# A change to a kernel

A Trainium2 kernel in raw Bass. Each change is traced through the code before it is run; then its result is given, and at the end why.

## The inputs

The reference program's inputs, by name, type and shape:

~~~text
x: float32 [2, 1024, 256]
cond_1024: float32 [2, 256]
L0_cond_weight: float32 [1, 256, 256, 1]
L0_ffn_weight: float32 [256, 256]
L0_ffn_aux_weight1: float32 [256, 256]
L0_ffn_aux_weight2: float32 [256, 256]
L0_ffn_bias: float32 [256]
L1_cond_Wq1: float32 [256, 256]
L1_cond_bq1: float32 [256]
L1_cond_Wq2: float32 [256, 256]
L1_cond_bq2: float32 [256]
L1_cond_Wk1: float32 [256, 256]
L1_cond_bk1: float32 [256]
L1_cond_Wk2: float32 [256, 256]
L1_cond_bk2: float32 [256]
L1_cond_Wv: float32 [512, 256]
L1_cond_bv: float32 [256]
L1_cond_alpha: float32 []
L1_ffn_clip_x: float32 [1]
L1_ffn_clip_down: float32 [1]
L1_ffn_w_gate: float32 [704, 256]
L1_ffn_w_up: float32 [704, 256]
L1_ffn_w_down: float32 [256, 704]
~~~

## The kernel

This version passes the check below. Parts that the changes do not touch are left out, as marked.

~~~python
import math
import struct
from contextlib import ExitStack
import concourse.bass as bass
from concourse import mybir
P = 128
B, L, D, I = 2, 1024, 256, 704
DC = D // P
NQ = L // D
TOK = B * L
NT = TOK // P
TPB = L // P
HALF = 512
NH = TOK // HALF
NG = NH
QP = 256
NP = TOK // QP
PPB = L // QP
IF = I // P
IREST = I - IF * P
IC = IF + 1
QMAX = 127.0
MAGIC = 1.5 * 2.0 ** 23
MIX_SCALE = 1.0 / math.sqrt(D)
ATT_SCALE = 1.0 / math.sqrt(D)
F32 = mybir.dt.float32
F32R = mybir.dt.float32r
BF16 = mybir.dt.bfloat16
I8 = mybir.dt.int8
ALU = mybir.AluOpType
ACT = mybir.ActivationFunctionType
X_AXIS = mybir.AxisListType.X
TWO_BF16_ONES = struct.unpack("<f", struct.pack("<I", 0x3F803F80))[0]
assert 2 * IREST == P and DC == 2 and B == 2
def misc_schedule():
    after_scores = {}
    for g in range(1, NG):
        for c in range(DC):
            after_scores[2 * (g - 1) + c] = ("query", g, c)
    after_attend = {4: ("gate", 0), 5: ("gate", 1), 6: ("up", 0)}
    order = [after_scores[0], after_scores[1]]
    for g in range(2, NP):
        order.append(("out", g - 2))
        order += [t[g] for t in (after_scores, after_attend) if g in t]
    at_end = [("out", NP - 2), ("tile", 0), ("up", 1), ("tile", 1)]
    return after_scores, after_attend, at_end, order + at_end
def build_block(nc, x, xT, columns, mix_w, mix_wT, l0_wT, l0_a1, l0_a2, wq1, wq2, wq2T, bq2, wk1, wk2, wk2T, bk2,
                wv, w_gate, w_up, w_down, out):
    after_scores, after_attend, at_end, misc_order = misc_schedule()
    misc_at = {item: n for n, item in enumerate(misc_order)}
    def misc_reads(item):
        return sum(i[0] not in ("query",) for i in misc_order[:misc_at[item] + 1])
    units = [(i, tp * L) for tp in range(B) for i in range(IF)] + [(IF, 0)]
    NU = len(units)
    POOL_UNITS = [2, 4, 6, 8, 9]
    WARM0, WARM1 = 6, 5
    AHEAD = 1
    NMAX = NU - 2
    def units_upto(u, on_pool):
        return sum((v in POOL_UNITS) == on_pool for v in range(u + 1))
    def sums(u):
        return 2 * (u + 1)
    pieces = [(0, 0, "dve", "dve"), (0, 1, "act", "act"), (0, 2, "dve", "pool"), (0, 3, "dve", "pool"),
              (0, 4, "act", "act"), (0, IF, "dve", "dve"),
              (1, 0, "dve", "pool"), (1, 1, "act", "act"), (1, 2, "dve", "pool"), (1, 3, "dve", "pool"),
              (1, 4, "act", "act"), (1, IF, "dve", "pool"),
              (2, 0, "dve", "pool"), (2, 1, "act", "act"), (2, 2, "dve", "pool"), (2, 3, "dve", "pool"),
              (2, 4, "act", "act"),
              (3, 0, "dve", "pool"), (3, 1, "act", "act"), (3, 2, "dve", "pool"), (3, 3, "dve", "pool"),
              (3, 4, "act", "act")]
    def low_half_on(g, k):
        return "dve" if g == NP - 1 and k > 0 else "pool"
    def low_halves(g, k, engine):
        return sum(low_half_on(i, j) == engine for i in range(g + 1) for j in range(4) if (i, j) <= (g, k))
    def rounded_upto(piece, engine):
        return sum(q[2] == engine for q in pieces[:pieces.index(piece) + 1])
    def widened_upto(piece, engine):
        return sum(q[3] == engine for q in pieces[:pieces.index(piece) + 1])
    with ExitStack() as ctx:
        def sb(name, shape, dt, scope=ctx):
            return scope.enter_context(nc.sbuf_tensor(name, shape, dt))
        def sem(name):
            return ctx.enter_context(nc.semaphore(name))
        ident = sb("ident", [P, P], F32)
        identb = sb("identb", [P, P], BF16)
        ones = sb("ones", [P, P], F32)
        cols = sb("cols", [P, 19], F32)
# ... lines 88 to 91 left out
        VW = D + 2
# ... lines 93 to 96 left out
        gateT = sb("gateT", [P, DC, I], BF16)
        upT = sb("upT", [P, DC, I], BF16)
# ... lines 99 to 132 left out
        with ExitStack() as scope:
            wgn = sb("wgn", [P, IC, D], F32, scope)
            wun = sb("wun", [P, IC, D], F32, scope)
            wdn = sb("wdn", [P, DC, I], F32, scope)
            w8g = sb("w8g", [P, IC * D], BF16, scope)
        w8 = [w8g] + [wgn[:, k * IC // 2:(k + 1) * IC // 2, :].bitcast(BF16).rearrange("p a b -> p (a b)")
                      for k in range(2)]
        sb("hold_weights", [P, 2 * IC * D + DC * I + IC * D // 2], F32)
        with ExitStack() as scope:
            xh = sb("xh", [P, B, DC, NQ * D], F32R, scope)
# ... lines 143 to 160 left out
        with ExitStack() as scope:
            hid = sb("hid", [P, IF, TOK], F32, scope)
            hidr = sb("hidr", [P, L], F32, scope)
            hq = sb("hq", [P, IF, TOK], BF16, scope)
            hqr = sb("hqr", [P, L], BF16, scope)
            xq = sb("xq", [P, DC, TOK], BF16, scope)
            xi = sb("xi", [P, DC, TOK], I8, scope)
            hi8 = sb("hi8", [P, IF, TOK], I8, scope)
            hir = sb("hir", [P, L], I8, scope)
            sil = sb("sil", [P, 4, L], F32, scope)
            upc = sb("upc", [P, 2, L], F32, scope)
        ps = ctx.enter_context(nc.psum_tensor("ps", [P, 8, HALF], F32))
        MISC, MAXB = 7, 6
        own_bank = {("out", NP - 2): 2, ("tile", 0): 3, ("tile", 1): MAXB, ("up", 1): 4}
        down_bank = (5, 4)
        def o_bank(g, t):
            return t if g == NP - 1 else 4 + t
        def value_bank(v):
            return (6, 7, 4, 5)[v] if v < 4 else (5, 7, 4)[v % 3]
        def out_bank(n, c, s):
            return 0 if (n, c, s.start) == (NH - 1, DC - 1, D) else DC * n + c
        MIX_BANK = (6, 4)
        AMAX_BANK, HMAX_BANK, WARM_BANK = 1, 5, 7
        rrow = wvf[:, 0:B, :]
        bq2_row, bk2_row = on_s[:, 0, :], on_s[:, 1, :]
        junk_row = spread[:].bitcast(BF16)
# ... lines 187 to 197 left out
        def col(name, i=0, n=1):
            a = cs[name][0] + i
            return small[:, a:a + n]
        def flat(t):
            return t.rearrange("p a b -> p (a b)")
# ... lines 203 to 225 left out
        x1T_ready, x1h_ready, x1l_ready = sem("x1T_ready"), sem("x1h_ready"), sem("x1l_ready")
        q0_ps = sem("q0_ps")
        qh_ready, ql_ready = sem("qh_ready"), sem("ql_ready")
        v_ps, vh_ready, vl_ready = sem("v_ps"), sem("vh_ready"), sem("vl_ready")
        vxc_ready, rcol_ready = sem("vxc_ready"), sem("rcol_ready")
        rrow_ps, rrow_ready = sem("rrow_ps"), sem("rrow_ready")
        misc_ps, misc_used = sem("misc_ps"), sem("misc_used")
        s_ps, kmax_ready, kmaxT_ps = sem("s_ps"), sem("kmax_ready"), sem("kmaxT_ps")
        top_ready, top_ps, d_ready, p_ready = sem("top_ready"), sem("top_ps"), sem("d_ready"), sem("p_ready")
        pth_ready, ptl_ready = sem("pth_ready"), {e: sem(f"ptl_ready_{e}") for e in ("dve", "pool")}
        o_ps, o_ready, rank_ps = sem("o_ps"), sem("o_ready"), sem("rank_ps")
        sige_ready = sem("sige_ready")
        winv_ready, w8_ready = sem("winv_ready"), sem("w8_ready")
        pool_step, dve_step = sem("pool_step"), sem("dve_step")
        am_ready, amT_ps = sem("am_ready"), sem("amT_ps")
        scales_ready = sem("scales_ready")
        ix_ready, xi_dve, xi_act = sem("ix_ready"), sem("xi_dve"), sem("xi_act")
        xq_dve, xq_act, xq_pool = sem("xq_dve"), sem("xq_act"), sem("xq_pool")
        gate_ps, up_ps, sil_ready, upc_ready = sem("gate_ps"), sem("up_ps"), sem("sil_ready"), sem("upc_ready")
        hid_dve, hid_pool = sem("hid_dve"), sem("hid_pool")
        hm_ready, hmT_ps, ih_ready = sem("hm_ready"), sem("hmT_ps"), sem("ih_ready")
        downT_ps, downT_ready = sem("downT_ps"), sem("downT_ready")
        rounded = {e: sem(f"rounded_{e}") for e in ("dve", "act")}
        hq_ready = {e: sem(f"hq_ready_{e}") for e in ("dve", "act", "pool")}
        yT_ps, yT_ready, stored = sem("yT_ps"), sem("yT_ready"), sem("stored")
        def blocks(bank):
            return ps[:, bank, :].rearrange("p (c n) -> p c n", c=DC)
        def x_rows(b, c):
            return x[b].rearrange("(c p q) f -> c p (q f)", p=P, q=NQ)[c]
        def half(n):
            return slice((n % 2) * HALF, (n % 2 + 1) * HALF)
        def hidden(u):
            i, t = units[u]
            return hid[:, i, t:t + L] if i < IF else hidr[:]
        def queries(t, g, k):
            return t[:, 0, k, (g // 2) % 2 * HALF + g % 2 * QP:(g // 2) % 2 * HALF + (g % 2 + 1) * QP]
        def query_group(t, g, c):
            return t[:, 0, c, half(g)]
        def piece_of(full, short, piece):
            n, i = piece[:2]
            s = slice(n * HALF, (n + 1) * HALF)
            return full[:, i, s] if i < IF else short[:, s]
        def x_piece(t, n, c):
            return t[:, c, n * HALF:(n + 1) * HALF]
        def multiplied(u):
            pool_has_it = u in POOL_UNITS
            return hid_pool if pool_has_it else hid_dve, units_upto(u, pool_has_it) + (not pool_has_it)
        block = ctx.enter_context(nc.Block())
        @block.sync
        def _(sp):
            def two_tiles(w):
                return w.rearrange("(c p) n -> p c n", p=P)
# ... lines 278 to 288 left out
            def x_turned(n):
                sp.dma_start(xTs[:, n], xT[n].rearrange("c p t -> p c t")).then_inc(ld_xT[n], 16)
# ... lines 291 to 299 left out
            sp.dma_start(wk1s[:], two_tiles(wk1)).then_inc(ld_k1, 16)
            x_turned(2)
            sp.dma_start(wvf[:], wv.rearrange("(c p) n -> p c n", p=P)).then_inc(ld_v, 16)
            x_turned(3)
            sp.wait_ge(g_ps, 1)
            sp.wait_ge(vec_ps, 1)
            sp.wait_ge(uw_ready, 2 * DC)
            for w, wn in ((w_gate, wgn), (w_up, wun)):
                sp.dma_start(wn[:, 0:IF, :], w[0:IF * P, :].rearrange("(c p) n -> p c n", p=P)).then_inc(ld_ffn, 16)
                for side in range(2):
                    sp.dma_start(wn[side * IREST:(side + 1) * IREST, IF, :], w[IF * P:I, :]).then_inc(ld_ffn, 16)
            sp.dma_start(wdn[:], w_down.rearrange("(c p) n -> p c n", p=P)).then_inc(ld_ffn, 16)
            for n in range(NH - 1):
                for c in range(DC):
                    sp.wait_ge(yT_ready, n * DC + c + 1)
                    sp.dma_start(out[n, c], x1T[:, n, c, :]).then_inc(stored, 16)
            n = NH - 1
            sp.wait_ge(yT_ready, n * DC + 1)
            sp.dma_start(out[n, 0], x1T[:, n, 0, :]).then_inc(stored, 16)
            for k in range(2):
                s = slice(k * D, (k + 1) * D)
                sp.wait_ge(yT_ready, n * DC + 2 + k)
                sp.dma_start(out[n, 1, :, s], x1T[:, n, 1, s]).then_inc(stored, 16)
            sp.wait_ge(stored, 16 * (NH * DC + 1))
        @block.scalar
        def _(act):
            act.dma_start(cols[:], columns).then_inc(ld_cols, 16)
            act.wait_ge(ones_ready, 1)
            act.activation(col("junk"), ones[:, 0:1], ACT.Sqrt)
            def copy(dst, src, ready):
                act.activation(dst, src, ACT.Copy).then_inc(ready, 1)
            def row_norms():
                act.wait_ge(ld_mixT, 16)
                act.activation(flat(wsq), flat(wlT), ACT.Square).then_inc(wsq_ready, 1)
                act.wait_ge(s2_ready, 1)
                act.activation(col("rt", 0, 4), col("s2", 0, 4), ACT.Sqrt).then_inc(rt_ready, 1)
            def x0_hi(h, cs=range(DC)):
                for c in cs:
                    act.wait_ge(ld_x0[h][c], 16)
                    copy(xh[:, 0, c, half(h)], xn[:, 0, c, half(h)], xh_ready)
            def x1_hi(c):
                act.wait_ge(ld_x1[c], 16)
                copy(xh[:, 1, c, :], xn[:, 1, c, :], xh_ready)
            def mixT_hi(b):
                act.wait_ge(ld_cols, 16)
                for i in range(DC):
                    act.wait_ge(wT_ps, b * DC + i + 1)
                    act.activation(wTh[:, b, i, :], ps[:, MIX_BANK[b] + i, 0:D], ACT.Copy,
                                   scale=ycol[:, b * DC + i:b * DC + i + 1]).then_inc(wTh_ready, 1)
            def mixed_hi(n, cs=range(DC)):
                for c in cs:
                    act.wait_ge(ct_ps, n * DC + c + 1)
                    copy(cth[:, n % 2, c, :], ps[:, c, :], cth_ready)
            def layer0_out(n):
                for c in range(DC):
                    act.wait_ge(h_ps, n * DC + c + 1)
                    act.activation(x1T[:, n, c, :], ps[:, 2 + c, :], ACT.Tanh,
                                   bias=cols[:, C_BIAS + c:C_BIAS + c + 1]).then_inc(tanh_ready, 1)
                for c in range(DC):
                    act.wait_ge(x1T_ready, n * DC + c + 1)
                    copy(x1h[:, n // 2, c, half(n)], x1T[:, n, c, :], x1h_ready)
# ... lines 361 to 384 left out
            mixed_hi(3)
            def query_hi(g, c, src):
                act.activation(query_group(xh, g, c), src, ACT.Identity, bias=col("ucol", c)).then_inc(qh_ready, 1)
            layer0_out(2)
            act.wait_ge(za_ready, 3)
# ... lines 390 to 396 left out
            def value_hi(v, bank):
                copy(vh[:, v, 0:D], ps[:, bank, 0:D], vh_ready)
            def softmax(g, between={}):
                for k in range(4):
                    act.wait_ge(d_ready, 4 * g + k + 1)
                    act.activation(prob[:, 2 * k:2 * k + 2, :], prob[:, 2 * k:2 * k + 2, :], ACT.Exp,
                                   scale=ATT_SCALE).then_inc(p_ready, 1)
                    if k == 0 and g >= 2:
                        act.wait_ge(o_ps, 2 * (g - 1))
                    act.wait_ge(p_ready, 4 * g + k + 1)
                    copy(pth[g % 2][:, 2 * k:2 * k + 2, :], prob[:, 2 * k:2 * k + 2, :], pth_ready)
                    if k in between:
                        between[k]()
            def out_hi(item):
                act.wait_ge(misc_ps, misc_at[item] + 1)
                kind, n = item
                g, tiles = (n, 2) if kind == "out" else (NP - 1, 1)
                at_token = g * QP + (0 if kind == "out" else n * P)
                src = ps[:, own_bank.get(item, MISC), 0:tiles * D].rearrange("p (t c q) -> p t c q", t=tiles, c=DC)
                dst = outT[:, :, at_token:at_token + tiles * P].rearrange("p c (t q) -> p c t q", t=tiles)
                copy(dst, src.rearrange("p t c q -> p c t q"), misc_used)
            def extra_read(item):
                act.wait_ge(misc_ps, misc_at[item] + 1)
                if item[0] == "query":
                    query_hi(item[1], item[2], ps[:, MISC, :])
                elif item[0] in ("out", "tile"):
                    out_hi(item)
                else:
                    src = ps[:, own_bank.get(item, MISC), :].bitcast(BF16)
                    kind, c = item
                    act.activation((gateT if kind == "gate" else upT)[:, c, :], src[:, 0:I],
                                   ACT.Copy).then_inc(misc_used, 1)
            for v in range(NT):
                act.wait_ge(v_ps, v + 1)
                value_hi(v, value_bank(v))
            extra_read(after_scores[0])
            def rank_rows():
                act.wait_ge(rrow_ps, 1)
                copy(flat(rrow), ps[:, MISC, :], rrow_ready)
            softmax(0, {1: rank_rows})
            extra_read(after_scores[1])
            softmax(1)
            for g in range(2, NP):
                extra_read(("out", g - 2))
                if g in after_scores:
                    extra_read(after_scores[g])
                softmax(g, {2: lambda: extra_read(after_attend[g])} if g in after_attend else {})
            extra_read(at_end[0])
            act.activation(col("junk"), ones[:, 0:1], ACT.Silu)
            for item in at_end[1:]:
                extra_read(item)
            act.wait_ge(ix_ready, 1)
            act.wait_ge(misc_used, misc_reads(("tile", 1)))
            act.activation(x_piece(xi, 0, 1), x_piece(outT, 0, 1), ACT.Copy, scale=col("ix")).then_inc(xi_act, 1)
            act.wait_ge(xi_act, 1)
            copy(x_piece(xq, 0, 1), x_piece(xi, 0, 1), xq_act)
            act.wait_ge(xi_dve, 2)
            copy(x_piece(xq, 1, 0), x_piece(xi, 1, 0), xq_act)
            act.activation(x_piece(xi, 2, 0), x_piece(outT, 2, 0), ACT.Copy, scale=col("ix")).then_inc(xi_act, 1)
            act.wait_ge(scales_ready, 1)
            def silu(u, s=slice(0, L)):
                act.activation(sil[:, u % 4, s], flat(ps[:, 4 * (u % 2):4 * (u % 2) + 2, :])[:, s], ACT.Silu,
                               scale=gus[:, units[u][0]:units[u][0] + 1]).then_inc(sil_ready, 1)
            def up_copy(u):
                m, up_row = units_upto(u, True) - 1, IC + units[u][0]
                act.wait_ge(up_ps, sums(u))
                if m >= 2:
                    act.wait_ge(hid_pool, m - 1)
                act.activation(upc[:, m % 2, :], flat(ps[:, 4 * (u % 2) + 2:4 * (u % 2) + 4, :]), ACT.Copy,
                               scale=gus[:, up_row:up_row + 1]).then_inc(upc_ready, 1)
            for u in range(NU):
# ... lines 468 to 478 left out
            for c in range(DC):
                act.wait_ge(downT_ps, c + 1)
                copy(downT[:, :, c * P:(c + 1) * P],
                     ps[:, down_bank[c], :].bitcast(BF16)[:, 0:IC * P].rearrange("p (i n) -> p i n", i=IC), downT_ready)
            act.wait_ge(ih_ready, 1)
            for q in pieces:
                if q[2] == "act":
                    act.activation(piece_of(hi8, hir, q), piece_of(hid, hidr, q), ACT.Copy,
                                   scale=col("ih")).then_inc(rounded["act"], 1)
                if q[3] == "act":
# ... lines 489 to 491 left out
        def _(dve):
            steps = [0]
            def link(ins):
                steps[0] += 1
                ins.then_inc(dve_step, 1)
                dve.wait_ge(dve_step, steps[0])
            def low(dst, src, hi, ready):
                dve.tensor_tensor(dst, src, hi.bitcast(F32), ALU.subtract).then_inc(ready, 1)
            dve.memset(gateT[:, 0, 0:HALF].bitcast(F32), TWO_BF16_ONES).then_inc(warm_ready, 1)
            dve.memset(ones[:], 1.0).then_inc(ones_ready, 1)
            dve.wait_ge(ones_ready, 1)
# ... lines 503 to 517 left out
            def row_scales(b):
                for o in range(DC):
                    dve.tensor_scalar(diag[:, b, o, :], ident[:], col("dn", o * B + b), None,
                                      ALU.mult).then_inc(diag_ready, 1)
# ... lines 522 to 526 left out
            def mixT_lo(b):
                for i in range(DC):
                    dve.wait_ge(wTh_ready, b * DC + i + 1)
                    dve.scalar_tensor_tensor(out=wTl[:, b, i, :], in0=ps[:, MIX_BANK[b] + i, 0:D],
                                             scalar=ycol[:, b * DC + i:b * DC + i + 1], in1=wTh[:, b, i, :].bitcast(F32),
                                             op0=ALU.mult, op1=ALU.subtract).then_inc(wTl_ready, 1)
            mixT_lo(0)
            row_scales(1)
            def mixed_lo(n, cs=range(DC)):
                for c in cs:
                    dve.wait_ge(cth_ready, n * DC + c + 1)
                    low(ctl[:, n % 2, c, :], ps[:, c, :], cth[:, n % 2, c, :], ctl_ready)
            def layer0_add(n):
                dve.wait_ge(ld_xT[n], 16)
                for c in range(DC):
                    dve.wait_ge(tanh_ready, n * DC + c + 1)
                    t = x1T[:, n, c, :]
                    dve.scalar_tensor_tensor(out=t, in0=xTs[:, n, c, :], scalar=1.0, in1=t, op0=ALU.mult,
                                             op1=ALU.add, accum_out=col("xs", n * DC + c)).then_inc(x1T_ready, 1)
# ... lines 546 to 592 left out
            def broadcast_softmax():
                dve.wait_ge(ea_ready, B)
                link(dve.tensor_scalar(col("se", 0, 2), col("ea", 0, 2), float(L), None, ALU.mult))
                link(dve.reciprocal(col("re", 0, 2), col("se", 0, 2)))
                link(dve.tensor_tensor(col("re", 0, 2), col("re", 0, 2), col("ea", 0, 2), ALU.mult))
                link(dve.tensor_scalar(col("nap", 0, 2), col("re", 0, 2), scal[:, 0:1], -1.0, ALU.mult, ALU.mult))
                link(dve.tensor_scalar(col("coef", 0, 2), col("nap", 0, 2), float(L), 1.0, ALU.mult, ALU.add))
                dve.wait_ge(sige_ready, 1)
                link(dve.tensor_scalar(col("sg", 0, 2), col("ew", 0, 2), 1.0, None, ALU.add))
                link(dve.reciprocal(col("sg", 0, 2), col("sg", 0, 2)))
                link(dve.tensor_scalar(col("sg127", 0, 2), col("sg", 0, 2), 1.0 / QMAX, None, ALU.mult))
            def rank_one_vectors():
                xs = col("xs", 0, 8).rearrange("p (b h c) -> p b h c", b=B, h=2)
                link(dve.tensor_tensor(col("xsum", 0, 4).rearrange("p (b c) -> p b c", b=B), xs[:, :, 0, :],
                                       xs[:, :, 1, :], ALU.add))
                for b in range(B):
                    into = [col(v, 0, 4).rearrange("p (c b) -> p c b", b=B)[:, :, b] for v in ("vx", "vc")]
                    dve.tensor_scalar(into[0], col("xsum", b * DC, DC), col("nap", b), None,
                                      ALU.mult).then_inc(vxc_ready, 1)
                    dve.tensor_scalar(into[1], cols[:, C_COND + b * DC:C_COND + (b + 1) * DC], col("coef", b), None,
                                      ALU.mult).then_inc(vxc_ready, 1)
            def query_lo(g, c, src):
                dve.wait_ge(qh_ready, g * DC + c + 1)
                dve.scalar_tensor_tensor(out=query_group(xl, g, c), in0=src, scalar=col("ucol", c),
                                         in1=query_group(xh, g, c).bitcast(F32), op0=ALU.add,
                                         op1=ALU.subtract).then_inc(ql_ready, 1)
# ... lines 619 to 624 left out
            def value_lo(v, bank):
                dve.wait_ge(vh_ready, v + 1)
                dve.tensor_scalar(tcol[:, v:v + 1], ps[:, bank, D:D + 1], col("bb0"), None, ALU.add)
                low(vl[:, v, 0:D], ps[:, bank, 0:D], vh[:, v, 0:D], vl_ready)
            def key_max(g, h):
                dve.wait_ge(s_ps, 2 * g + h + 1)
                ins = dve.tensor_reduce(kmax[:, h, :], flat(ps[:, 2 * h:2 * h + 2, :]).rearrange("p (k q) -> p q k", k=4),
                                        X_AXIS, ALU.max)
                if h:
                    link(ins)
                    dve.tensor_tensor(kmax[:, 0, :], kmax[:, 0, :], kmax[:, 1, :], ALU.max).then_inc(kmax_ready, 1)
            def query_max(g):
                t = tcol[:, 2 * g:2 * g + 2]
                dve.wait_ge(kmaxT_ps, g + 1)
                link(dve.tensor_reduce(col("mx", 0, 2), ps[:, MAXB, 0:QP].rearrange("p (t k) -> p t k", t=2), X_AXIS,
                                       ALU.max))
                link(dve.tensor_tensor(col("m2", 0, 2), col("mx", 0, 2), t, ALU.add))
                dve.tensor_tensor(col("nb", 0, 2), col("m2", 0, 2), t, ALU.subtract).then_inc(top_ready, 1)
            def distances(g, between={}):
                dve.wait_ge(top_ps, g + 1)
                link(dve.tensor_copy(qmax, ps[:, MAXB, QP:2 * QP]))
                for k in range(4):
                    if g >= 1:
                        e = low_half_on(g - 1, k)
                        dve.wait_ge(ptl_ready[e], low_halves(g - 1, k, e))
                    dve.tensor_tensor(prob[:, 2 * k:2 * k + 2, :], ps[:, k, :].rearrange("p (k q) -> p k q", k=2),
                                      qmax.unsqueeze(1).broadcast_to([P, 2, QP]), ALU.subtract).then_inc(d_ready, 1)
                    if k in between:
                        between[k]()
            def prob_lo(g):
                for k in range(4):
                    if low_half_on(g, k) == "dve":
                        dve.wait_ge(pth_ready, 4 * g + k + 1)
                        low(ptl[:, g % 2, 2 * k:2 * k + 2, :], prob[:, 2 * k:2 * k + 2, :],
                            pth[g % 2][:, 2 * k:2 * k + 2, :], ptl_ready["dve"])
            def attention_out(g, tiles=(0, 1)):
# ... lines 661 to 667 left out
                for t in tiles:
                    dve.scalar_tensor_tensor(out=on_s[:, t, :], in0=ps[:, o_bank(g, t), 0:D], scalar=col("rl", t),
                                             in1=rrow[:, g // PPB, :], op0=ALU.mult,
                                             op1=ALU.add).then_inc(o_ready, 1)
                dve.wait_ge(o_ready, 2 * g + tiles[-1] + 1)
            def absolute_max(dst, src, axes):
                dve.tensor_reduce(dst, src, axes, ALU.max, apply_absolute_value=True).then_inc(am_ready, 1)
            def out_max(g):
                absolute_max(amax[:, g:g + 1], on_s, mybir.AxisListType.XY)
            def ffn_weight_scales(k, part):
                dve.wait_ge(ld_ffn, 16 * 7)
                wn, at_col, n = ((wgn, 0, IC // 2), (wun, IC, IC // 2), (wdn, 2 * IC, DC // 2))[k]
                s = slice(at_col + part * n, at_col + (part + 1) * n)
                link(dve.tensor_reduce(wmax[:, s], wn[:, part * n:(part + 1) * n, :], X_AXIS, ALU.max,
                                       apply_absolute_value=True))
                link(dve.tensor_scalar(wsc[:, s], wmax[:, s], 1.0 / QMAX, None, ALU.mult))
                dve.reciprocal(winv[:, s], wsc[:, s]).then_inc(winv_ready, 1)
            def extra_lo(item):
                dve.wait_ge(misc_ps, misc_at[item] + 1)
                query_lo(item[1], item[2], ps[:, MISC, :])
            def rank_one_columns():
                dve.wait_ge(rank_ps, 1)
                for c in range(DC):
                    dve.scalar_tensor_tensor(out=col("rcol", c * B, B), in0=col("coef", 0, 2),
                                             scalar=cols[:, C_BV + c:C_BV + c + 1],
                                             in1=ps[:, MISC, 2 * c:2 * c + 2],
                                             op0=ALU.mult, op1=ALU.add).then_inc(rcol_ready, 1)
# ... lines 695 to 722 left out
            prob_lo(NP - 1)
            dve.wait_ge(am_ready, NP - 1)
            dve.wait_ge(misc_ps, misc_at[("out", NP - 2)] + 1)
            absolute_max(on_x[:, 2 * D:2 * D + 1], amax[:, 0:NP - 1], X_AXIS)
            attention_out(NP - 1, (0,))
            absolute_max(on_x[:, 2 * D + 1:], on_s[:, 0, :], X_AXIS)
            attention_out(NP - 1, (1,))
            dve.wait_ge(am_ready, NP + 1)
            absolute_max(col("am"), on_x[:, D:], X_AXIS)
            dve.wait_ge(amT_ps, 1)
# ... lines 733 to 736 left out
            def x_round(n, c):
                dve.tensor_scalar(x_piece(xi, n, c), x_piece(outT, n, c), col("ix"), None,
                                  ALU.mult).then_inc(xi_dve, 1)
            dve.wait_ge(misc_used, misc_reads(("tile", 1)))
            def x_widen(n, c, count):
                dve.wait_ge(xi_dve, count)
                dve.tensor_copy(x_piece(xq, n, c), x_piece(xi, n, c)).then_inc(xq_dve, 1)
# ... lines 744 to 752 left out
            def multiply(u, s=slice(0, L)):
                i, k = units[u][0], u % 2
                dve.scalar_tensor_tensor(out=hidden(u)[:, s], in0=flat(ps[:, 4 * k + 2:4 * k + 4, :])[:, s],
                                         scalar=gus[:, IC + i:IC + i + 1], in1=sil[:, u % 4, s], op0=ALU.mult,
                                         op1=ALU.mult).then_inc(hid_dve, 1)
            maxima_taken = [0]
            def hidden_max(u, n=1):
                i, t = units[u]
                for v in range(u, u + n):
                    dve.wait_ge(*multiplied(v))
                m = maxima_taken[0]
                maxima_taken[0] += 1
                dve.tensor_reduce(hmax[:, m:m + 1], hidden(u) if n == 1 else hid[:, i:i + n, t:t + L],
                                  X_AXIS if n == 1 else mybir.AxisListType.XY, ALU.max,
                                  apply_absolute_value=True).then_inc(hm_ready, 1)
            def unit(u):
                dve.wait_ge(sil_ready, u + 2)
                dve.wait_ge(up_ps, sums(u))
                multiply(u)
# ... lines 772 to 797 left out
            def down_out(n, c, s=slice(0, HALF)):
                t = x1T[:, n, c, s]
                dve.scalar_tensor_tensor(out=t, in0=ps[:, out_bank(n, c, s), s], scalar=col("dsc", c), in1=t,
                                         op0=ALU.mult, op1=ALU.add).then_inc(yT_ready, 1)
            def widen(q):
                dve.wait_ge(rounded[q[2]], rounded_upto(q, q[2]))
                dve.tensor_copy(piece_of(hq, hqr, q), piece_of(hi8, hir, q)).then_inc(hq_ready["dve"], 1)
# ... lines 805 to 829 left out
        def _(pool):
# ... lines 831 to 834 left out
            pool.wait_ge(ident_ready, 1)
            pool.tensor_copy(identb[:], ident[:]).then_inc(ident_ready, 1)
            def x_lo(b, c, s, part):
                pool.wait_ge(xh_ready, part)
                pool.tensor_tensor(xl[:, b, c, s], xn[:, b, c, s], xh[:, b, c, s].bitcast(F32),
                                   ALU.subtract).then_inc(xl_pool, 1)
            steps = [0]
            def link(ins):
                steps[0] += 1
                ins.then_inc(pool_step, 1)
                pool.wait_ge(pool_step, steps[0])
            def x1_lo(n):
                for c in range(DC):
                    pool.wait_ge(x1h_ready, n * DC + c + 1)
                    pool.tensor_tensor(x1l[:, n // 2, c, half(n)], x1T[:, n, c, :],
                                       x1h[:, n // 2, c, half(n)].bitcast(F32), ALU.subtract).then_inc(x1l_ready, 1)
# ... lines 851 to 856 left out
            def ffn_weight(k, rows, n):
                wn = (wgn, wun, wdn)[k]
                pool.wait_ge(winv_ready, 2 * k + rows[0] // n + 1)
                if k == 1:
                    pool.wait_ge(w8_ready, IC)
                for i in rows:
                    j = k * IC + i
# ... lines 864 to 867 left out
                    pool.tensor_scalar(w8[k][:, i * width:(i + 1) * width], w, -MAGIC, 1.0, ALU.add,
                                       ALU.mult).then_inc(w8_ready, 1)
            def prob_lo(g):
                for k in range(4):
                    if low_half_on(g, k) == "pool":
                        pool.wait_ge(pth_ready, 4 * g + k + 1)
                        pool.tensor_tensor(ptl[:, g % 2, 2 * k:2 * k + 2, :], prob[:, 2 * k:2 * k + 2, :],
                                           pth[g % 2][:, 2 * k:2 * k + 2, :].bitcast(F32),
                                           ALU.subtract).then_inc(ptl_ready["pool"], 1)
# ... lines 877 to 883 left out
            def x_widen(n, c, rounded_by, count):
                pool.wait_ge(rounded_by, count)
                pool.tensor_copy(x_piece(xq, n, c), x_piece(xi, n, c)).then_inc(xq_pool, 1)
# ... lines 887 to 901 left out
        def _(pe):
            def square_mm(bank, aT, b):
                for m in range(DC):
                    for k in range(DC):
                        last = pe.matmul(ps[:, bank, m * D:(m + 1) * D], aT[:, k, m * P:(m + 1) * P], b[:, k, :],
                                         start=(k == 0), stop=(k == DC - 1))
                return last
            def keep_warm(bank, n):
                for _ in range(n):
                    pe.matmul(ps[:, bank, :], identb[:], gateT[:, 0, 0:HALF], start=True, stop=True)
            def three_passes(dst, operands, before=None):
                passes = [p for ah, al, bh, bl in operands for p in ((ah, bh), (ah, bl), (al, bh))]
                for n, (a, b) in enumerate(passes):
                    if before:
                        before(n)
                    last = pe.matmul(dst, a, b, start=(n == 0), stop=(n == len(passes) - 1))
                return last
# ... lines 919 to 936 left out
            def project(n):
                pe.wait_ge(ctl_ready, DC * (n + 1))
                if n == 0:
                    pe.wait_ge(ml_ready, 1)
                for c in range(DC):
                    if n >= 1:
                        pe.wait_ge(tanh_ready, (n - 1) * DC + c + 1)
                    three_passes(ps[:, 2 + c, :], [(mh[:, k, c * P:(c + 1) * P], ml[:, k, c * P:(c + 1) * P],
                                                    cth[:, n % 2, k, :], ctl[:, n % 2, k, :])
                                                   for k in range(DC)]).then_inc(h_ps, 1)
            def warm(n):
                for _ in range(n):
                    pe.matmul(ps[:, 0, :], gateT[:, 0, 0:P], gateT[:, 0, 0:HALF], start=True, stop=True)
            def scaled_T(b):
                pe.wait_ge(diag_ready, DC * (b + 1))
                for i in range(DC):
                    for o in range(DC):
                        last = pe.matmul(ps[:, MIX_BANK[b] + i, o * P:(o + 1) * P], wl[:, o, i * P:(i + 1) * P],
                                         diag[:, b, o, :], start=True, stop=True)
                    last.then_inc(wT_ps, 1)
            def cond_vectors(at_col, w):
                for m in range(DC):
                    for k in range(DC):
                        last = pe.matmul(ps[:, 7, at_col + 2 * m:at_col + 2 * m + 2], w[:, k, m * P:(m + 1) * P],
                                         ycol[:, k:k + DC + 1:DC], start=(k == 0), stop=(k == DC - 1))
                return last
            def query(g, c, bank):
                b = g // 2
                pe.wait_ge(x1l_ready, DC * (g + 1))
                return three_passes(ps[:, bank, :], [(gh[:, k, c * P:(c + 1) * P], gl[:, k, c * P:(c + 1) * P],
                                                      x1h[:, b, k, half(g)], x1l[:, b, k, half(g)])
                                                     for k in range(DC)])
# ... lines 969 to 1006 left out
            def value(v, bank):
                b, t = v // TPB, slice((v % TPB) * P, (v % TPB + 1) * P)
                if v % 4 == 0:
                    pe.wait_ge(x1l_ready, DC * (v // 4 + 1))
                return three_passes(ps[:, bank, 0:VW], [(x1h[:, b, k, t], x1l[:, b, k, t], wvh[:, k, :], wvl[:, k, :])
                                                        for k in range(DC)])
# ... lines 1013 to 1029 left out
            def key_max_T(g):
                pe.wait_ge(kmax_ready, g + 1)
                for t in range(2):
                    last = pe.transpose(ps[:, MAXB, t * P:(t + 1) * P], kmax[:, 0, t * P:(t + 1) * P], ident[:])
                last.then_inc(kmaxT_ps, 1)
            def spread_top(g):
                pe.wait_ge(top_ready, g + 1)
                for t in range(2):
                    last = pe.transpose(ps[:, MAXB, QP + t * P:QP + (t + 1) * P], col("nb", t).broadcast_to([P, P]),
                                        ident[:])
                last.then_inc(top_ps, 1)
            def attend(g, also=None):
                b = g // PPB
                if g == 0:
                    pe.wait_ge(vl_ready, NT)
                    pe.wait_ge(ones_ready, 3)
                for t in range(2):
                    if g >= 1:
                        pe.wait_ge(o_ready, 2 * (g - 1) + t + 1)
                    def before(n):
                        if t == 0 and n % 6 == 0:
                            e = low_half_on(g, n // 6)
                            pe.wait_ge(ptl_ready[e], low_halves(g, n // 6, e))
                        if also and (t, n) in also:
                            also[(t, n)]()
                    q = slice(t * P, (t + 1) * P)
                    three_passes(ps[:, 4 + t, 0:VW],
                                 [(pth[g % 2][:, k, q], ptl[:, g % 2, k, q], vh[:, b * TPB + k, :], vl[:, b * TPB + k, :])
                                  for k in range(TPB)], before).then_inc(o_ps, 1)
            def attend_last():
                g, b = NP - 1, B - 1
                def product(t, k, w, v, **ends):
                    return pe.matmul(ps[:, o_bank(g, t), 0:VW], w[:, k, t * P:(t + 1) * P], v[:, b * TPB + k, :],
                                     start=ends.get("start", False), stop=ends.get("stop", False))
                def high_halves(m, t):
                    for k in (2 * m, 2 * m + 1):
                        product(t, k, pth[g % 2], vh, start=(k == 0))
                        product(t, k, pth[g % 2], vl)
                def low_halves_of(m, t):
                    e = low_half_on(g, m)
                    pe.wait_ge(ptl_ready[e], low_halves(g, m, e))
                    for k in (2 * m, 2 * m + 1):
                        last = product(t, k, ptl[:, g % 2], vh, stop=(k == TPB - 1))
                    return last
                for m in range(3):
                    pe.wait_ge(pth_ready, 4 * g + m + 1)
                    if m == 0:
                        pe.wait_ge(d_ready, 4 * g + 2)
                    for t in range(2):
                        high_halves(m, t)
                    if m == 2:
                        do_extra(at_end[0])
                    if m >= 1:
                        for t in range(2):
                            low_halves_of(m - 1, t)
                pe.wait_ge(pth_ready, 4 * g + 4)
                for t in range(2):
                    high_halves(3, t)
                    low_halves_of(2, t)
                    low_halves_of(3, t).then_inc(o_ps, 1)
            def misc_turn(item):
                if misc_at[item] == 0:
                    pe.wait_ge(vl_ready, NT - 2)
                    return
                if misc_at[item] == 1:
                    pe.wait_ge(rrow_ready, 1)
                kind, *at_ = [i for i in misc_order[:misc_at[item]] if i not in own_bank][-1]
                if kind == "query":
                    pe.wait_ge(ql_ready, DC * at_[0] + at_[1] + 1)
                else:
                    pe.wait_ge(misc_used, misc_reads((kind, *at_)))
            def out_T(item):
                kind, n = item
                g, tiles = (n, (0, 1)) if kind == "out" else (NP - 1, (n,))
                pe.wait_ge(o_ready, 2 * g + tiles[-1] + 1)
                for m, t in enumerate(tiles):
                    for c in range(DC):
                        at_col = m * D + c * P
                        last = pe.transpose(ps[:, own_bank.get(item, MISC), at_col:at_col + P],
                                            on_s[:, t, c * P:(c + 1) * P], ident[:])
                return last
            def ffn_weight_T(kind, c):
                k = {"gate": 0, "up": 1}[kind]
                pe.wait_ge(w8_ready, (k + 1) * IC)
                dst = ps[:, own_bank.get((kind, c), MISC), :].bitcast(BF16)
                for i in range(IC):
                    m = P if i < IF else IREST
                    last = pe.transpose(dst[:, i * P:i * P + m], w8[k][0:m, i * D + c * P:i * D + (c + 1) * P],
                                        identb[0:m, 0:m])
                return last
            def down_weight_T(c):
                pe.wait_ge(w8_ready, 2 * IC + DC)
                dst = ps[:, down_bank[c], :].bitcast(BF16)
                for i in range(IF):
                    pe.transpose(dst[:, i * P:(i + 1) * P], w8[2][:, c * I + i * P:c * I + (i + 1) * P], identb[:])
                pe.transpose(dst[:, IF * P:IC * P], w8[2][:, (c + 1) * I - P:(c + 1) * I], identb[:])
                pe.transpose(dst[0:IREST, IF * P:IC * P], w8[2][:, (c + 1) * I - IREST:(c + 1) * I],
                             identb[:]).then_inc(downT_ps, 1)
            def do_extra(item):
                if item not in own_bank:
                    misc_turn(item)
                elif item[0] == "up":
                    pe.wait_ge(o_ready, 2 * (NP - 2) + 2)
                else:
                    pe.wait_ge(d_ready, 4 * NP)
                if item[0] == "query":
                    last = query(item[1], item[2], MISC)
                elif item[0] in ("out", "tile"):
                    last = out_T(item)
                else:
                    last = ffn_weight_T(*item)
                last.then_inc(misc_ps, 1)
            def rank_rows():
                pe.wait_ge(ql_ready, DC + 1)
                pe.wait_ge(rcol_ready, DC)
                for b in range(B):
                    for c in range(DC):
                        last = pe.transpose(ps[:, MISC, b * D + c * P:b * D + (c + 1) * P],
                                            col("rcol", c * B + b).broadcast_to([P, P]), ident[:])
                last.then_inc(rrow_ps, 1)
            def values(vs):
                for v in vs:
                    if v == 0:
                        pe.wait_ge(wv_ready, 8)
                        pe.wait_ge(za_ready, 3)
                    if v == 2:
                        pe.wait_ge(x1T_ready, DC * NH)
                    if v >= 4:
                        pe.wait_ge(vl_ready, v - 2)
                    if v == 4:
                        pe.wait_ge(rcol_ready, DC)
                    value(v, value_bank(v)).then_inc(v_ps, 1)
            def rank_column(m):
                if m == 0:
                    pe.wait_ge(vxc_ready, 2 * B)
                    pe.wait_ge(vl_ready, 2)
                for k in range(DC):
                    for n, (w, v) in enumerate(((wvf[:, DC + k, :], "vx"), (wvf[:, k, :], "vc"))):
                        last = pe.matmul(ps[:, MISC, 2 * m:2 * m + 2], w[:, m * P:(m + 1) * P], col(v, k * B, B),
                                         start=(k == 0 and n == 0), stop=(k == DC - 1 and n == 1))
                return last
            def values_before_rank():
                values((2, 3))
                rank_column(0)
            values((0, 1))
            project(3)
            scores(0, {4: values_before_rank, 6: lambda: rank_column(1).then_inc(rank_ps, 1)})
            values(range(4, 9))
            key_max_T(0)
            values(range(9, 13))
            spread_top(0)
            values(range(13, NT))
            do_extra(after_scores[0])
            for g in range(1, NP):
                scores(g, {4: lambda: do_extra(("out", g - 2))} if g >= 2 else {4: rank_rows})
                if g in after_scores:
                    do_extra(after_scores[g])
                attend(g - 1, {(0, 15): lambda: key_max_T(g), (1, 3): lambda: spread_top(g)})
                if g in after_attend:
                    do_extra(after_attend[g])
            attend_last()
            for item in at_end[1:]:
                do_extra(item)
            def ffn_half(u, g, a):
                i, t0 = units[u]
                k = u % 2
                for side in range(1 if i < IF else 2):
                    lo, m = (0, P) if i < IF else (side * IREST, IREST)
                    t = t0 + side * L + a * HALF
                    h = t // HALF
                    if h < 2:
                        pe.wait_ge(xq_dve, h + 1)
                        pe.wait_ge(xq_act, h + 1)
                    else:
                        pe.wait_ge(xq_pool, 2 * (h - 1))
                    for c in range(DC):
                        last = pe.matmul(ps[lo:lo + m, 4 * k + 2 * g + a, :], (gateT, upT)[g][:, c, i * P:i * P + m],
                                         xq[:, c, t:t + HALF], start=(c == 0), stop=(c == DC - 1))
                return last.then_inc(up_ps if g else gate_ps, 1)
            def up_read(u):
                return (upc_ready, units_upto(u, True)) if u in POOL_UNITS else multiplied(u)
            def spread_max(column, bank):
                return pe.transpose(ps[:, bank, 0:P], column.broadcast_to([P, P]), ident[:])
            pe.wait_ge(am_ready, NP + 2)
            spread_max(col("am"), AMAX_BANK).then_inc(amT_ps, 1)
            keep_warm(0, 7)
            pe.wait_ge(misc_used, misc_reads(misc_order[-1]))
            for a in range(2):
                for g in range(2):
                    ffn_half(0, g, a)
            for g in range(2):
                for a in range(2):
                    ffn_half(1, g, a)
            def gate(u):
                pe.wait_ge(sil_ready, u)
                for a in range(2):
                    ffn_half(u, 0, a)
            gate(2)
            for u in range(2, NU):
                if u + 1 < NU:
                    gate(u + 1)
                pe.wait_ge(*up_read(u - 2))
                for a in range(2):
# ... lines 1233 to 1243 left out
            def down(n):
                b = n // 2
                side = slice(b * IREST, (b + 1) * IREST)
                def product(i, c, start, stop, s=slice(0, HALF)):
                    dst, w = ps[:, out_bank(n, c, s), s], slice(c * P, (c + 1) * P)
                    if i < IF:
                        t = n * HALF
                        return pe.matmul(dst, downT[:, i, w], hq[:, i, t + s.start:t + s.stop], start=start, stop=stop)
                    t = n % 2 * HALF
                    return pe.matmul(dst, downT[side, IF, w], hqr[side, t + s.start:t + s.stop], start=start,
                                     stop=stop)
                def piece_ready(i):
                    q = [q for q in pieces if q[:2] == (n, i)]
                    if q:
                        pe.wait_ge(hq_ready[q[0][3]], widened_upto(q[0], q[0][3]))
                order = list(range(IC)) if n < 2 else [IF] + list(range(IF))
                last_block = n == NH - 1
                for i in order:
# ... lines 1262 to 1276 left out
INPUTS = ["x", "x_turned", "columns", "L0_cond_weight", "mix_turned", "L0_ffn_turned", "L0_ffn_aux_weight1",
# ... lines 1278 to 1292 left out
def kernel(**inputs):
# ... lines 1294 to 1298 left out
    for name, a in laid_out(np, {name: np.asarray(a) for name, a in inputs.items()}).items():
        arrays[f"in_{name}"] = a
        args.append(nc.dram_tensor(f"in_{name}", a.shape, mybir.dt.from_np(a.dtype), kind="ExternalInput").ap())
    args.append(nc.dram_tensor("result", (NH, DC, P, HALF), F32, kind="ExternalOutput").ap())
# ... lines 1303 to 1307 left out
~~~

## The check

Each version is built for the chip and then run in the instruction-level simulator with its race detector on. The run must end, and the outputs must be finite and agree with the reference within bounds. A version can fail by a data race, a semaphore race, a deadlock, NaN or inf, wrong values, a read of memory that it has not written, or a refusal by the build. The simulator fills memory that was never written with NaN and refuses most reads of bytes that still belong to an earlier tile.

## Change 1, to the kernel above

~~~diff
--- before.py
+++ after.py
@@ -37,16 +37,15 @@
     for g in range(1, NG):
         for c in range(DC):
             after_scores[2 * (g - 1) + c] = ("query", g, c)
-    after_attend = {4: ("gate", 0), 5: ("gate", 1), 6: ("up", 0)}
     order = [after_scores[0], after_scores[1]]
     for g in range(2, NP):
         order.append(("out", g - 2))
-        order += [t[g] for t in (after_scores, after_attend) if g in t]
-    at_end = [("out", NP - 2), ("tile", 0), ("up", 1), ("tile", 1)]
-    return after_scores, after_attend, at_end, order + at_end
+        order += [after_scores[g]] if g in after_scores else []
+    at_end = [("out", NP - 2), ("tile", 0), ("tile", 1)]
+    return after_scores, at_end, order + at_end
 def build_block(nc, x, xT, columns, mix_w, mix_wT, l0_wT, l0_a1, l0_a2, wq1, wq2, wq2T, bq2, wk1, wk2, wk2T, bk2,
                 wv, w_gate, w_up, w_down, out):
-    after_scores, after_attend, at_end, misc_order = misc_schedule()
+    after_scores, at_end, misc_order = misc_schedule()
     misc_at = {item: n for n, item in enumerate(misc_order)}
     def misc_reads(item):
         return sum(i[0] not in ("query",) for i in misc_order[:misc_at[item] + 1])
@@ -171,7 +170,7 @@
             upc = sb("upc", [P, 2, L], F32, scope)
         ps = ctx.enter_context(nc.psum_tensor("ps", [P, 8, HALF], F32))
         MISC, MAXB = 7, 6
-        own_bank = {("out", NP - 2): 2, ("tile", 0): 3, ("tile", 1): MAXB, ("up", 1): 4}
+        own_bank = {("out", NP - 2): 2, ("tile", 0): 3, ("tile", 1): MAXB}
         down_bank = (5, 4)
         def o_bank(g, t):
             return t if g == NP - 1 else 4 + t
@@ -235,7 +234,7 @@
         pth_ready, ptl_ready = sem("pth_ready"), {e: sem(f"ptl_ready_{e}") for e in ("dve", "pool")}
         o_ps, o_ready, rank_ps = sem("o_ps"), sem("o_ready"), sem("rank_ps")
         sige_ready = sem("sige_ready")
-        winv_ready, w8_ready = sem("winv_ready"), sem("w8_ready")
+        winv_ready, w8_ready, w8_turned = sem("winv_ready"), sem("w8_ready"), sem("w8_turned")
         pool_step, dve_step = sem("pool_step"), sem("dve_step")
         am_ready, amT_ps = sem("am_ready"), sem("amT_ps")
         scales_ready = sem("scales_ready")
@@ -309,6 +308,12 @@
                 for side in range(2):
                     sp.dma_start(wn[side * IREST:(side + 1) * IREST, IF, :], w[IF * P:I, :]).then_inc(ld_ffn, 16)
             sp.dma_start(wdn[:], w_down.rearrange("(c p) n -> p c n", p=P)).then_inc(ld_ffn, 16)
+            for k, wT in enumerate((gateT, upT)):
+                for i in range(IC):
+                    m = P if i < IF else IREST
+                    sp.wait_ge(w8_ready, k * IC + i + 1)
+                    sp.dma_start_transpose(wT[:, :, i * P:i * P + m],
+                                           w8[k][0:m, i * D:(i + 1) * D]).then_inc(w8_turned, 16)
             for n in range(NH - 1):
                 for c in range(DC):
                     sp.wait_ge(yT_ready, n * DC + c + 1)
@@ -419,13 +424,8 @@
                 act.wait_ge(misc_ps, misc_at[item] + 1)
                 if item[0] == "query":
                     query_hi(item[1], item[2], ps[:, MISC, :])
-                elif item[0] in ("out", "tile"):
+                else:
                     out_hi(item)
-                else:
-                    src = ps[:, own_bank.get(item, MISC), :].bitcast(BF16)
-                    kind, c = item
-                    act.activation((gateT if kind == "gate" else upT)[:, c, :], src[:, 0:I],
-                                   ACT.Copy).then_inc(misc_used, 1)
             for v in range(NT):
                 act.wait_ge(v_ps, v + 1)
                 value_hi(v, value_bank(v))
@@ -440,7 +440,7 @@
                 extra_read(("out", g - 2))
                 if g in after_scores:
                     extra_read(after_scores[g])
-                softmax(g, {2: lambda: extra_read(after_attend[g])} if g in after_attend else {})
+                softmax(g)
             extra_read(at_end[0])
             act.activation(col("junk"), ones[:, 0:1], ACT.Silu)
             for item in at_end[1:]:
@@ -1108,15 +1108,6 @@
                         last = pe.transpose(ps[:, own_bank.get(item, MISC), at_col:at_col + P],
                                             on_s[:, t, c * P:(c + 1) * P], ident[:])
                 return last
-            def ffn_weight_T(kind, c):
-                k = {"gate": 0, "up": 1}[kind]
-                pe.wait_ge(w8_ready, (k + 1) * IC)
-                dst = ps[:, own_bank.get((kind, c), MISC), :].bitcast(BF16)
-                for i in range(IC):
-                    m = P if i < IF else IREST
-                    last = pe.transpose(dst[:, i * P:i * P + m], w8[k][0:m, i * D + c * P:i * D + (c + 1) * P],
-                                        identb[0:m, 0:m])
-                return last
             def down_weight_T(c):
                 pe.wait_ge(w8_ready, 2 * IC + DC)
                 dst = ps[:, down_bank[c], :].bitcast(BF16)
@@ -1128,16 +1119,12 @@
             def do_extra(item):
                 if item not in own_bank:
                     misc_turn(item)
-                elif item[0] == "up":
-                    pe.wait_ge(o_ready, 2 * (NP - 2) + 2)
                 else:
                     pe.wait_ge(d_ready, 4 * NP)
                 if item[0] == "query":
                     last = query(item[1], item[2], MISC)
-                elif item[0] in ("out", "tile"):
+                else:
                     last = out_T(item)
-                else:
-                    last = ffn_weight_T(*item)
                 last.then_inc(misc_ps, 1)
             def rank_rows():
                 pe.wait_ge(ql_ready, DC + 1)
@@ -1185,8 +1172,6 @@
                 if g in after_scores:
                     do_extra(after_scores[g])
                 attend(g - 1, {(0, 15): lambda: key_max_T(g), (1, 3): lambda: spread_top(g)})
-                if g in after_attend:
-                    do_extra(after_attend[g])
             attend_last()
             for item in at_end[1:]:
                 do_extra(item)
@@ -1212,6 +1197,7 @@
                 return pe.transpose(ps[:, bank, 0:P], column.broadcast_to([P, P]), ident[:])
             pe.wait_ge(am_ready, NP + 2)
             spread_max(col("am"), AMAX_BANK).then_inc(amT_ps, 1)
+            pe.wait_ge(w8_turned, 16 * 2 * IC)
             keep_warm(0, 7)
             pe.wait_ge(misc_used, misc_reads(misc_order[-1]))
             for a in range(2):
~~~

### Trace

**Step 1. Hunks, in order.**
- `misc_schedule`: `after_attend` goes; the order loses ("gate",0), ("gate",1), ("up",0), ("up",1).
- `own_bank`: ("up",1), on bank 4, goes.
- New semaphore `w8_turned`.
- SP: 12 transposing DMAs from `w8[0]`, `w8[1]` (bf16, SBUF) into `gateT`, `upT`; waits on `w8_ready`, increments `w8_turned`.
- ACT: the branch that copied PSUM into `gateT`/`upT` goes, along with its `misc_used` increments; `softmax(g)` loses `between`.
- PE: `ffn_weight_T` goes with its `w8_ready` wait; `do_extra` loses the up branch with its `o_ready` wait; the `after_attend` call goes.
- PE: new `pe.wait_ge(w8_turned, 16 * 2 * IC)` before `keep_warm(0, 7)`.

**Step 2. Do the three engines still agree on the misc order?** With NG=4, NP=8, `misc_order` is q(1,0), q(1,1), out0, q(2,0), out1, q(2,1), out2, q(3,0), out3, q(3,1), out4, out5, out6, tile0, tile1: 15 items. PE issues `after_scores[0]` before the loop and `after_scores[1]` at g=1. At g=2 it issues out0 inside `scores` and then q(2,0). At g=5 it issues out3 and q(3,1), at g=7 only out5; then out6 inside `attend_last`, then tile0, tile1. ACT reads in that order: two queries around `softmax(0)`, then out(g-2) and the query of g, then `at_end`. The indices in `misc_ps` waits therefore match.

**Step 3. Does reuse of bank 7 stay guarded?** `misc_turn` looks up the last earlier item outside `own_bank`. For out3 it was ("gate",0); it is now q(3,0), so PE waits `ql_ready` >= 2*3+0+1 = 7. `query_lo` increments that after reading the bank, and it first waited `qh_ready`, so ACT's read precedes too. For out4 the predecessor is q(3,1), wait 8. For out5 it is out4, so `misc_used` >= 5 (out0 to out4), and each `out_hi` adds one. The same pairing already exists for out1 after q(2,0). No count is unreachable: the total of `misc_used` is 9 (seven outs, two tiles), and `misc_reads(("tile",1))` gives 9.

**Step 4. Were the removed waits protecting anything else?** The up branch waited `o_ready` >= 14 before bank 4 was overwritten. `ffn_half(1, ...)` writes banks 4 to 7. `out_T(("out",6))` waits `o_ready` >= 2*6+1+1 = 14, and `pe.wait_ge(am_ready, NP + 2)` comes later still, after DVE's last attention reads. Bank 0 for `keep_warm` and bank 1 for `spread_max` held `o_bank(7, t)`; the same `am_ready` wait covers those reads. Banks 6 and 7 are covered by `misc_used` >= 9.

**Step 5. Who writes `w8` before each transpose?** Pool increments `w8_ready` once per row in `ffn_weight`; that function is partly left out, as are its calls. The SP thresholds run 1..6 for k=0 and 7..12 for k=1. With rows in ascending order, threshold k*6+i+1 means chunk i is written. The printed `rows[0] // n + 1` against `winv_ready` indicates two consecutive parts per weight, and `if k == 1: pool.wait_ge(w8_ready, IC)` puts k=1 after all six of k=0. The printed increments come from one engine, on the instruction that writes `w8`; the Trainium skill's GPSIMD page says completion joins all eight cores with writes landed. So a threshold is met by its own row.

**Step 6. Is a source overwritten while a DMA reads it?** `w8g` is a buffer of its own. `w8[1]` is `wgn[:, 0:3, :]` as bf16, 3*256*2 = 1536 = IC*D elements; `w8[2]` is `wgn[:, 3:6, :]`, disjoint. Writing `w8[1]` overwrites raw gate weights, but only after they were all consumed. `hold_weights` keeps the whole region, 2*IC*D + DC*I + IC*D//2 floats, from later scopes. The last chunk reads 64 rows, `0:IREST`, which both the load and the rounding cover.

**Step 7. Are old readers of `gateT` ordered before the DMA?** DVE memsets `gateT[:, 0, 0:HALF]` and the warming matmuls read it. The raw weights are loaded only after SP's `g_ps` and `vec_ps` waits; DVE's scales wait `ld_ffn` 112, pool waits `winv_ready`, and SP waits `w8_ready`. Any warming before `g_ps` is thus ordered, since PE matmuls complete in program order. The call sites of `warm` are among left-out lines; no printed call falls between. The printed `keep_warm(0, 7)` follows `w8_turned`.

**Step 8. Does the completion wait suffice?** Two weights times six chunks gives 12 DMAs, 16 each: 192 = 16*2*6. The wait is for the whole total, so partial engine completions of several DMAs sharing the semaphore cannot satisfy it early. PE is the reader of `gateT`/`upT`, and the wait precedes every `ffn_half`.

**Step 9. Can SP now block someone?** SP's later work is the output stores, which need `yT_ready`, much later. Its loads, including `wdn`, are issued before the loop. Pool's progress towards `w8_ready` 12 depends on DVE scales and softmax work, none of which waits on SP's stores or `w8_turned`. PE blocks on 192 only after attention, when ACT and DVE need nothing further from it for `w8`. No cycle appears.

**Step 10. Is the operand legal, and is the layout right?** The DMA page of the Trainium skill requires HWDGE, an SBUF destination, 2-byte data, partitions a multiple of 16 and 32-byte alignment. SP is HWDGE; bf16 is used; source partitions are 128 or 64. Destination offsets step 256 bytes per chunk, and 1408 = 44*32 bytes per c. Source offsets step 512 bytes. SBUF to SBUF is a listed xbar case. The transposed [m, 256] has 256 rows, placed as [128, 2, m]: element [p, c, j] should be source [j, c*128+p], which is what the removed `ffn_weight_T` produced. The skill does not say how the builder folds 256 columns over a 3-D destination; the natural order is c-major. Columns 0..703 are all written (5*128+64), so `i*P:i*P+m` reads no unwritten byte.

**Step 11. Is the stream-exclusivity warning met?** The skill warns of silent corruption with two transposing streams. All twelve issue from SP; no printed line transposes by DMA elsewhere, and no remote write exists.

**Step 12. Weighing.** No ordering fault was found. The riskiest access is the transposing DMA into `gateT`; its read side is closed by `pe.wait_ge(w8_turned, 16 * 2 * IC)` and its source by `sp.wait_ge(w8_ready, k * IC + i + 1)`. What remains is the builder's acceptance of the 3-D destination and the folding order. The forecast is a pass, with a build refusal as the main alternative.

Verdict before the run: it passes the check (chance of passing: 66 in 100).

### Result

The version passed the check. It also gave the right result on a Trainium2 chip.

## Why change 1 passed

A near version failed with a data race:

~~~text
RaceCondition: Single-core race (core 0)
READ(gateT) without proper synchronization with prior op WRITE(gateT) that updates w8_turned to 16, but this READ only waited on w8_turned >= 0. The prior op is SDMA packets on HWDGE queue of SP (qSPDynamicHW) engines 0,1,2,3,4,5,6,7,8,9,10,11,12,13,14,15 (#31 on engine 0).
Prior Instruction I-87 :  SP DmaTransposeAnt wait:S[w8_ready]>=1 out=[dt.bfloat16@gateT_set:[[1408, 128], [704, 2], [1, 128]]] in=[dt.bfloat16@w8g_set:[[1536, 128], [1, 256]]] tile_src_rows=16 tile_src_cols=128  update:S[w8_turned]+=16
[cut]
~~~

From that version to this one:

~~~diff
--- before.py
+++ after.py
@@ -1198,7 +1198,7 @@
             pe.wait_ge(am_ready, NP + 2)
             spread_max(col("am"), AMAX_BANK).then_inc(amT_ps, 1)
+            pe.wait_ge(w8_turned, 16 * 2 * IC)
             keep_warm(0, 7)
             pe.wait_ge(misc_used, misc_reads(misc_order[-1]))
-            pe.wait_ge(w8_turned, 16 * 2 * IC)
             for a in range(2):
                 for g in range(2):
~~~

The easiest place to break is the warm-up, not the FFN matmuls. `keep_warm` has PE read `gateT[:, 0, 0:HALF]`, columns 0 to 511 at c=0. The SP transposes for k=0, i=0 to 3 now write those bytes.

In the kernel before the change, PE was already ordered after ACT's write there. `misc_turn` for ("out",3) looked back to ("gate",0) and waited on `misc_used`. Removing the gate items removes that order, and `w8_turned` is all that replaces it. `pe.wait_ge(w8_turned, 16 * 2 * IC)`, 192 for 12 DMAs of 16, stands before `keep_warm(0, 7)` and so covers both the warm-up and every `ffn_half`.

In the near version the same wait stood after `keep_warm` and the `misc_used` wait. Its message reports a READ of `gateT` that had waited only on `w8_turned >= 0`, against I-87, the first transpose. The message does not name the reader; it is the warm-up matmul, the only PE read of `gateT` that the moved line newly covers, since moving that line alone cleared the race.

The rule comes from the DMA skill page: data has landed only at the full semaphore count. The warm-up's product goes to bank 0, which `ffn_half(0, 0, 0)` restarts, so chip harm from the near version is doubtful; not run.

The trace in hindsight. Step 7 decided it, with "The printed `keep_warm(0, 7)` follows `w8_turned`"; step 8 supplied the total of 192. The closing step named the right wait, but spoke only of its read side and did not single out the warm-up.

Step 9 is too broad in "ACT and DVE need nothing further from it for `w8`", which holds for producing `w8[0]` and `w8[1]`: ACT still waits on `downT_ps`, raised by PE's `down_weight_T`, which turns `w8[2]`. This makes no cycle, because `w8_turned` does not depend on it.

Step 10's doubt about the 3-D destination is settled: the build accepted it, I-87 prints `[[1408, 128], [704, 2], [1, 128]]`, and values agreed in the simulator and on the chip. Step 5 rested on the partly left-out `ffn_weight`, and step 7 on unprinted `warm` calls.

To carry over. When a buffer's writer moves from a compute engine to a DMA, find every reader of those bytes that comes after the DMA, including warm-up matmuls whose result is discarded, and check that on each engine that reads them the full-count wait, or a wait that follows from it, stands before the first of them.
